# A change to a kernel

A Trainium2 kernel in raw Bass. Each change is traced through the code before it is run; then its result is given, and at the end why.

## The inputs

The reference program's inputs, by name, type and shape:

~~~text
L0_attn_x: float32 [1, 2048, 128]
L0_attn_Wq: float32 [128, 128]
L0_attn_bq: float32 [128]
L0_attn_Wk: float32 [128, 128]
L0_attn_bk: float32 [128]
L0_attn_Wv: float32 [128, 128]
L0_attn_bv: float32 [128]
L0_attn_Wo: float32 [128, 128]
L0_attn_bo: float32 [128]
L0_attn_U: float32 [8, 8]
L0_attn_V: float32 [8, 8]
L0_ffn_Wqkv: float32 [6, 128, 3072]
L0_ffn_q_scale: float32 [6, 64]
L0_ffn_k_scale: float32 [6, 64]
L0_ffn_Wo: float32 [6, 1024, 128]
L0_ffn_ln_g: float32 [6, 128]
L0_ffn_ln_b: float32 [6, 128]
L0_ffn_W1: float32 [6, 128, 682]
L0_ffn_b1: float32 [6, 682]
L0_ffn_W2: float32 [6, 341, 128]
L0_ffn_b2: float32 [6, 128]
~~~

## The kernel

This version passes the check below. Parts that the changes do not touch are left out, as marked.

~~~python
from contextlib import ExitStack
import numpy as np
import concourse.bass as bass
from concourse import mybir
F32 = mybir.dt.float32
BF16 = mybir.dt.bfloat16
F32R = mybir.dt.float32r
ALU = mybir.AluOpType
ACT = mybir.ActivationFunctionType
AX = mybir.AxisListType
P = 128
T = 2048
NT = T // P
CH = 512
NC = T // CH
# ... lines 16 to 19 left out
MAXROW = len(PAIRS) * HD
STACK = 64
VC = 32
DEPTH = 6
DH = 64
INNER = H * DH
WIN = 32
NP = H // 2
FF = int(P * 4 * 2 / 3)
FM = -(-FF // P)
FL = FF - (FM - 1) * P
NEG = -1.0e30
def tables():
# ... lines 33 to 36 left out
    base = (half.astype(np.float64) + 0.4 * DH) / (1.4 * DH)
    base = np.concatenate([base, base])
    local = (np.arange(T) % P - P // 2) / (WIN // 2)
    scale = base[None, :] ** local[:, None]
# ... lines 41 to 43 left out
    rot = np.stack([8.0 * lay(cos * scale), 8.0 * lay(sin * scale), lay(cos / scale), lay(sin / scale)], 1)
    carry = np.tile(base ** (P / (WIN // 2)), 2)[:, None]
# ... lines 46 to 49 left out
    ident = np.eye(P)
    f = lambda a: np.ascontiguousarray(a, dtype=np.float32)
    return {"rot": f(rot), "carry": f(carry), "mask": f(mask), "ident": f(ident)}
# ... lines 53 to 58 stand in the diff
EVERY = 5
CUTS = [(n, layer, slice(c, c + width)) for n, width, total in (("Wqkv", CH, 3 * INNER), ("W1", FF, 2 * FF))
        for layer in range(DEPTH) for c in range(0, total, width)]
V_BANKS = (5, 6, 7, 4)
SCALE = 1.0 / float(np.sqrt(np.float32(HD)))
SEMS = ("ld_id ld_tab ld_x0 ld_x1 ld_w ld_bd const zeroA idb lnA sqA rA_arg rA_ln rA_exp rA_fix fold_mm fold xT_mm xT skew z_mm z_hi z_rest z_mid z_sub z_low "
        "v_mm va ld_stack0 ld_stack1 ld_stack2 ld_stack3 sc_mm sc_max nm_max nm_T nm_part ld_max0 ld_max1 pr_mm E_out0 E_out1 E_out2 pv o_ev "
        "ld_o0 ld_o1 ld_cut cut st_cut "
        "ld_wqkv0 ld_wqkv1 ld_wqkv2 ld_wo ld_mask mask zeroB ld_gains0 ld_gains1 ld_w1 ld_w2 ld_cols0 ld_cols1 ld_rot0 ld_rot1 "
        "q_out k_out v_out qT_out0 qT_out1 kT_out0 kT_out1 oT_out y_out mean_out var_out up_out0 up_out1 up_out2 down_out att_out fin_out "
        "x_hi x_lo proj0 proj1 proj2 sq0 sq1 ss0 ss1 rB_arg rB_ln rB_exp rB_sq rB_t rB_f rB_r "
# ... lines 70 to 76 stand in the diff
    def wait_ge(self, sem, count):
        if count > self.top.get(sem.name, 0):
            self.e.wait_ge(sem, count)
# ... lines 80 to 100 stand in the diff
       "finish": "fin_out"}
def bank_users():
    users, last = {}, {}
    def take(stage, unit):
        if unit is not None:
            of = BANKS[stage][unit % 2]
            users[stage, unit] = [last[b] for b in of if b in last]
# ... lines 108 to 114 stand in the diff
        take("output", tile(u - 5))
# ... lines 116 to 130 stand in the diff
    for u in range(H * NT + AHEAD):
        for c in range(NC):
            if u >= AHEAD:
# ... lines 134 to 139 left out
def memory(nc, ctx, d):
# ... lines 141 to 144 left out
    m.x_rows = d["x"].rearrange("a (i p) d -> p (a i) d", p=P)
    def sb(c, n, shape, dt=F32):
        return c.enter_context(nc.sbuf_tensor(n, shape, dt))
    def ps(c, n, shape, dt=F32):
        return c.enter_context(nc.psum_tensor(n, shape, dt))
    m.stream = [sb(ctx, f"stream{i}", [P, T + 1]) for i in range(2)]
# ... lines 151 to 153 left out
    m.ones = sb(ctx, "ones", [P, P])
    m.carry = sb(ctx, "carry", [P, 1])
    m.mask_bf = sb(ctx, "mask_bf", [P, 2, NP, 2 * WIN], BF16)
    with ExitStack() as a:
# ... lines 158 to 176 left out
        m.PT = [sb(a, f"PT{i}", [P, CH]) for i in range(NPT)]
        m.w_raw_b, m.w_cut_b = sb(a, "w_raw_b", [P, CH]), sb(a, "w_cut_b", [P, 2, CH], F32R)
        m.o_h = [sb(a, f"o_h{i}", [P, CH]) for i in range(2)]
        m.S_ps = [ps(a, f"S_ps{i}", [P, 2, CH]) for i in range(2)]
        m.E_ps = [ps(a, f"E_ps{i}", [P, CH]) for i in range(3)]
        m.O_ps = ps(a, "O_ps", [P, CH])
        m.banks = [m.S_ps[0][:, 0, :], m.S_ps[0][:, 1, :], m.S_ps[1][:, 0, :], m.S_ps[1][:, 1, :], m.E_ps[0][:, :],
                   m.E_ps[1][:, :], m.E_ps[2][:, :], m.O_ps[:, :]]
    with ExitStack() as b:
        m.w_1 = sb(b, "w_1", [P, 2, 2 * FF], F32R)
        m.rot = [sb(b, f"rot{i}", [P, 4, DH]) for i in range(2)]
        m.x_cut = [sb(b, f"x_cut{i}", [P, 2, P], F32R) for i in range(2)]
        m.w_2, m.b_1, m.cols = sb(b, "w_2", [P, FM, P]), [sb(b, f"b_1{i}", [P, 2, FM]) for i in range(2)], [
            sb(b, f"cols{i}", [P, 3]) for i in range(2)]
# ... lines 191 to 204 left out
        m.mxB = sb(b, "mxB", [P, 3, H])
        m.o_T = sb(b, "o_T", [P, NP, P])
        m.xl, m.xl_cut = sb(b, "xl", [P, CH]), sb(b, "xl_cut", [P, 2, CH], F32R)
# ... lines 208 to 216 stand in the diff
    return m
def stack_rows(h, size):
    return slice(64 * (h % 2), 64 * (h % 2) + size)
def rows_of(h):
    return slice(h * HD, (h + 1) * HD)
def place(u):
    layer, i = divmod(u, NT)
    return layer, i, slice(i * P, (i + 1) * P)
def chunk_cols(g, skew=0):
    return slice(g * CH + skew, (g + 1) * CH + skew)
def mlp_width(k):
    return P if k < FM - 1 else FL
# ... lines 229 to 241 left out
class Banks:
    def __init__(self, m, s):
        self.m, self.s = m, s
    def one(self, stage, unit):
        b, = BANKS[stage][unit % 2]
        return self.m.ps[b // 2][:, b % 2, :]
    def two(self, stage, unit):
        return self.m.ps[BANKS[stage][unit % 2][0] // 2][:, :, :]
    def wait_free(self, w, stage, unit):
        for had, n in self.m.users[stage, unit]:
            w.wait_ge(self.s[OUT[had]], n + 1 - (CHUNKS - NC if had == "finish" else 0))
def wait_part_a(w, s):
    w.wait_ge(s["skew"], 2 * NC)
# ... lines 255 to 265 left out
def sync_a(e, w, m, s, d):
    for i in range(2):
        half = slice(i * NT // 2, (i + 1) * NT // 2)
        e.dma_start(m.x_tok[:, half, :], m.x_rows[:, half, :]).then_inc(s[f"ld_x{i}"], 16)
# ... lines 270 to 279 left out
    def stack(h):
        sl, base = h // 2 % 2, 64 * (h % 2)
        w.wait_ge(s["pr_mm"], 64 * (h - 3))
        w.wait_ge(s["zeroA"], 11)
        for part, done in enumerate(("z_hi", "z_mid", "z_low")):
# ... lines 285 to 290 left out
    def cut_weights(k):
        if 0 < k <= len(CUTS):
            n, layer, c = CUTS[k - 1]
# ... lines 294 to 296 left out
        if k < len(CUTS):
            n, layer, c = CUTS[k]
# ... lines 299 to 331 left out
def sync_b(e, w, m, s, d, out_rows):
# ... lines 333 to 345 left out
    def load_w1(n):
        for k in range(FM):
            w.wait_ge(s[f"up_mm{k}"], NC * n)
        for k in range(2):
            e.dma_start(m.w_1[:, k, :].bitcast(F32), m.cut_dram["W1"][k, n]).then_inc(s["ld_w1"], 16)
    def load_w2(n):
        w.wait_ge(s["down_mm"], NC * n)
        e.dma_start(m.w_2[:, 0:FM - 1, :], d["W2"][n][0:(FM - 1) * P, :].rearrange("(k p) n -> p k n", p=P)).then_inc(s["ld_w2"], 16)
        e.dma_start(m.w_2[0:FL, FM - 1, :], d["W2"][n][(FM - 1) * P:FF, :]).then_inc(s["ld_w2"], 16)
    def load_cols(n):
        b, cols, b_1, sem = d["b1"][n], m.cols[n % 2], m.b_1[n % 2], s[f"ld_cols{n % 2}"]
        w.wait_ge(s["down_out"], NC * (n - 1))
        for i in range(2):
            for k in range(FM):
                o, r = i * FF + k * P, mlp_width(k)
                e.dma_start(b_1[0:r, i, k:k + 1], b[o:o + r].rearrange("(p o) -> p o", o=1)).then_inc(sem, 16)
        for i, nme in enumerate(("ln_g", "ln_b", "b2")):
            e.dma_start(cols[:, i:i + 1], d[nme][n].rearrange("(p o) -> p o", o=1)).then_inc(sem, 16)
# ... lines 364 to 384 left out
    def load_sums():
        e.dma_start(m.sums[:, :], m.l_dram.rearrange("h (k c) -> (h k) c", k=P // H)).then_inc(s["ld_sums"], 16)
    def store_sums():
        w.wait_ge(s["sums_rec"], 1)
        e.dma_start(m.r_dram.rearrange("h (k c) -> (h k) c", k=P // H), m.sums[:, :]).then_inc(s["st_sums"], 16)
    def load_dense(g):
        w.wait_ge(s["st_sums"], 16)
        w.wait_ge(s["att_norm"], g)
        w.wait_ge(s["att_mm"], g)
        e.dma_start(m.y_part[:, :], m.y_dram[:, chunk_cols(g)]).then_inc(s["ld_att"], 16)
# ... lines 395 to 406 stand in the diff
    load_gains(0)
    load_sums()
# ... lines 409 to 415 stand in the diff
        if 0 < n < DEPTH and i == 0:
            load_qkv(n, 0)
        if tile(x - 3) is not None:
            shift_v(x - 3)
        if x == 8:
            store_sums()
# ... lines 422 to 428 stand in the diff
            load_wo(n)
# ... lines 430 to 436 stand in the diff
        if 0 < n < DEPTH and i == 0:
            load_qkv(n, 1)
        n, i = divmod(x - 7, NT)
        if 0 < n < DEPTH and i == 0:
            load_w1(n)
        n, i = divmod(x - 0, NT)
# ... lines 443 to 445 left out
            move_probs(x - 3)
        n, i = divmod(x, NT)
        if 0 <= n < DEPTH - 1 and i == NT // 2:
# ... lines 449 to 455 stand in the diff
        w.wait_ge(s["const"], 1 + i)
        e.memset(m.stream[i][64:P, 0:1], 0.0).then_inc(s["const"], 1)
    w.wait_ge(s["const"], 3)
    e.memset(m.bdV[:, :], 0.0).then_inc(s["zeroA"], 1)
    e.memset(m.bdU[:, :], 0.0).then_inc(s["zeroA"], 1)
    for h in range(4):
        rows = slice(64 * (h % 2) + 32, 64 * (h % 2) + STACK)
        w.wait_ge(s["zeroA"], 2 * h + 2)
        e.memset(m.QS[h // 2][rows, :], 0.0).then_inc(s["zeroA"], 1)
        w.wait_ge(s["zeroA"], 2 * h + 3)
        e.memset(m.KS[h // 2][rows, :], 1.0).then_inc(s["zeroA"], 1)
    w.wait_ge(s["zeroA"], 10)
    e.memset(m.va[:, :, :, :], 1.0).then_inc(s["zeroA"], 1)
    for g in range(NC):
        w.wait_ge(s["xT"], g + 1)
        w.wait_ge(s["zeroA"], 11)
        w.wait_ge(s["skew"], 2 * g)
        e.tensor_copy(m.stream[0][0:64, chunk_cols(g)], m.xn_T[0:64, chunk_cols(g)]).then_inc(s["skew"], 1)
        w.wait_ge(s["skew"], 2 * g + 1)
        e.tensor_copy(m.stream[0][64:P, chunk_cols(g, 1)], m.xn_T[64:P, chunk_cols(g)]).then_inc(s["skew"], 1)
    w.wait_ge(s["skew"], 2 * NC)
    for k, (n, layer, c) in enumerate(CUTS):
# ... lines 478 to 481 left out
        e.tensor_copy(hi, raw).then_inc(s["cut"], 1)
        w.wait_ge(s["cut"], 2 * k + 1)
        e.tensor_tensor(lo, raw, hi, ALU.subtract).then_inc(s["cut"], 1)
def gpsimd_b(e, w, m, s):
    view = lambda a: a.rearrange("p (h d) -> p h d", h=H)
    def low_x(u):
        if u is None:
            return
        layer, i, c = place(u)
        w.wait_ge(s["x_hi"], u + 1)
        e.tensor_tensor(m.x_cut[u % 2][:, 1, :], m.stream[0][:, c], m.x_cut[u % 2][:, 0, :], ALU.subtract).then_inc(s["x_lo"], 1)
    def scale_probs(u):
# ... lines 494 to 497 left out
        e.tensor_tensor(pb[:, :, :, :], pb[:, :, :, :],
                        m.mxB[:, 2, :].unsqueeze(1).unsqueeze(3).to_broadcast([P, 2, H, WIN]), ALU.mult).then_inc(s["pnorm"], 1)
    def rotary(u):
        if u is None:
            return
        layer, st = u // NT, u % 2
        w.wait_ge(s[f"ld_rot{st}"], 16 * (u // 2 + 1))
        w.wait_ge(s[f"ld_gains{layer % 2}"], 96 * (layer // 2 + 1))
# ... lines 506 to 509 left out
        e.tensor_tensor(m.rt[st][:, :, :], m.rot[st][:, :, :], m.gains[layer % 2][:, :, :], ALU.mult).then_inc(s["rt"], 1)
# ... lines 511 to 562 left out
def scalar_a(e, w, m, s, d):
# ... lines 564 to 579 left out
    def high_part(i, g):
        n = "qk"[i]
        w.wait_ge(s["z_mm"], NC * i + g + 1)
        e.activation(m.zp[n][:, 0, chunk_cols(g)], m.banks[(5 + NC * i + g) % 8], ACT.Identity,
                     bias=m.b_z["b" + n][:, 0:1]).then_inc(s["z_hi"], 1)
# ... lines 585 to 596 left out
        bank = m.banks[V_BANKS[g]]
# ... lines 598 to 620 left out
def scalar_b(e, w, m, s):
    banks = Banks(m, s)
# ... lines 623 to 629 left out
    def root_estimate(u):
# ... lines 631 to 638 left out
        e.activation(r[2][:, :], r[1][:, :], ACT.Exp, scale=-0.5).then_inc(s["rB_exp"], 1)
        w.wait_ge(s["rB_exp"], u + 1)
        e.activation(r[1][:, :], r[2][:, :], ACT.Square).then_inc(s["rB_sq"], 1)
    def turned_q(u, hf):
        if u is None:
            return
        bank = banks.one(f"q_turn{hf}", u).rearrange("p (a b) -> p a b", b=P)
        w.wait_ge(s[f"turn0{hf}"], u + 1)
        w.wait_ge(s["score_mm"], u)
        e.activation(m.q_T[:, 4 * hf:4 * hf + 4, :], bank, ACT.Copy).then_inc(s[f"qT_out{hf}"], 1)
    def turned_k(u, hf):
        if u is None:
            return
        bank = banks.one(f"k_turn{hf}", u).rearrange("p (a b) -> p a b", b=P)
        w.wait_ge(s[f"turn1{hf}"], u + 1)
        w.wait_ge(s["score_mm"], u - 1)
        w.wait_ge(s["zeroB"], 2)
        e.activation(m.k_T[u % 2][:, 4 * hf:4 * hf + 4, WIN:WIN + P], bank, ACT.Copy).then_inc(s["k_kept"], 1)
        w.wait_ge(s["score_mm"], u)
        w.wait_ge(s["ld_tab"], 16)
        e.activation(m.k_T[(u + 1) % 2][:, 4 * hf:4 * hf + 4, 0:WIN], bank[:, :, P - WIN:P], ACT.Copy,
                     scale=m.carry[:, 0:1]).then_inc(s[f"kT_out{hf}"], 1)
    def values_out(u):
# ... lines 662 to 665 left out
        e.activation(m.o_T[:, :, :].rearrange("p (g j) i -> p g (j i)", g=2), banks.two("values", u), ACT.Copy).then_inc(s["oT_out"], 1)
    def exponentials(u):
        if u is None:
            return
        pb, sc = m.pr[u % 2], banks.two("score", u).rearrange("p a (h w c) -> p (a h) w c", w=2, c=WIN)
        w.wait_ge(s["sm_max"], u + 1)
        w.wait_ge(s["pT"], u - 1)
        for h in range(H):
            a = e.activation(pb[:, :, h, :], sc[:, h, :, :], ACT.Exp, bias=m.mxB[:, 0, h:h + 1], scale=1.0)
        a.then_inc(s["smexp"], 1)
    def keep_v(u):
# ... lines 677 to 682 left out
        e.activation(m.v[u % NV][:, :].rearrange("p (a b) -> p a b", a=2), banks.two("v", u), ACT.Copy).then_inc(s["v_out"], 1)
    def high_x(u):
        if u is None:
            return
        layer, i, c = place(u)
        if layer:
            w.wait_ge(s["down_out"], (layer - 1) * NC + i // NC + 1)
        for j in range(3):
            w.wait_ge(s[f"proj{j}"], u - 1)
        e.activation(m.x_cut[u % 2][:, 0, :], m.stream[0][:, c], ACT.Copy).then_inc(s["x_hi"], 1)
# ... lines 693 to 736 stand in the diff
            w.wait_ge(s["up_out2"], c)
        if k == 1:
# ... lines 739 to 746 stand in the diff
        w.wait_ge(s["att_mm"], g + 1)
        e.activation(m.att[:, chunk_cols(g)], banks.one("att", g), ACT.Identity, bias=m.bo[:, 0:1]).then_inc(s["att_out"], 1)
    e.preload_act_table_set("natural_log_exp_and_others")
    wait_part_a(w, s)
    for u in range(FIRST, LAST):
        exponentials(tile(u - 4))
        squares(tile(u - 2), 1)
        turned_q(tile(u - 3), 0)
        turned_q(tile(u - 3), 1)
# ... lines 756 to 772 stand in the diff
def vector_a(e, w, m, s):
    mean, var = m.stat[:, 0, :], m.stat[:, 1, :]
    c, t, r = m.stat[:, 2, :], m.stat[:, 3, :], m.stat[:, 4, :]
    halves = [slice(i * NT // 2, (i + 1) * NT // 2) for i in range(2)]
    wide = lambda a: a.unsqueeze(2).to_broadcast([P, NT // 2, P])
    for i, hf in enumerate(halves):
        x = m.x_tok[:, hf, :]
        w.wait_ge(s[f"ld_x{i}"], 16)
        e.tensor_reduce(mean[:, hf], x, AX.X, ALU.add).then_inc(s["lnA"], 1)
        w.wait_ge(s["lnA"], 3 * i + 1)
        e.tensor_scalar(mean[:, hf], mean[:, hf], 1.0 / P, None, ALU.mult).then_inc(s["lnA"], 1)
        w.wait_ge(s["lnA"], 3 * i + 2)
        e.tensor_tensor(x, x, wide(mean[:, hf]), ALU.subtract).then_inc(s["lnA"], 1)
    for i, hf in enumerate(halves):
        w.wait_ge(s["sqA"], i + 1)
        e.tensor_reduce(var[:, hf], m.sq[:, hf, :], AX.X, ALU.add).then_inc(s["lnA"], 1)
    w.wait_ge(s["lnA"], 8)
    e.tensor_scalar(c, var, 1.0 / P, 1e-5, ALU.mult, ALU.add).then_inc(s["rA_arg"], 1)
    w.wait_ge(s["rA_exp"], 1)
    e.tensor_tensor(t, r, r, ALU.mult).then_inc(s["rA_fix"], 1)
    w.wait_ge(s["rA_fix"], 1)
    e.scalar_tensor_tensor(out=t, in0=t, scalar=-0.5, in1=c, op0=ALU.mult, op1=ALU.mult).then_inc(s["rA_fix"], 1)
    w.wait_ge(s["rA_fix"], 2)
    e.scalar_tensor_tensor(out=r, in0=t, scalar=1.5, in1=r, op0=ALU.add, op1=ALU.mult).then_inc(s["rA_fix"], 1)
    w.wait_ge(s["rA_fix"], 3)
    for i, hf in enumerate(halves):
        e.tensor_tensor(m.sq[:, hf, :], m.x_tok[:, hf, :], wide(r[:, hf]), ALU.mult).then_inc(s["lnA"], 1)
    for i, n in enumerate(("Wq", "Wk", "Wv")):
        w.wait_ge(s["fold_mm"], i + 1)
        e.tensor_scalar(m.w_z[n][:, :], m.banks[i + 1][:, 0:P], SCALE if i == 0 else 1.0, None, ALU.mult).then_inc(s["fold"], 1)
    for i, n in enumerate(("bq", "bk")):
        w.wait_ge(s["fold_mm"], i + 4)
        e.tensor_scalar(m.b_z[n][:, :], m.banks[i + 4][:, 0:1], SCALE if i == 0 else 1.0, None, ALU.mult).then_inc(s["fold"], 1)
# ... lines 806 to 812 left out
    e.tensor_tensor(m.bo[:, :], m.bo[:, :], m.banks[0][:, 0:1], ALU.add).then_inc(s["fold"], 1)
    def high_rest(i, g):
        n, c = "qk"[i], chunk_cols(g)
        w.wait_ge(s["z_hi"], NC * i + g + 1)
        e.scalar_tensor_tensor(out=m.z[n][:, c], in0=m.banks[(5 + NC * i + g) % 8], scalar=m.b_z["b" + n][:, 0:1],
                               in1=m.zp[n][:, 0, c], op0=ALU.add, op1=ALU.subtract).then_inc(s["z_rest"], 1)
    def low_part(i, g):
        n, c = "qk"[i], chunk_cols(g)
        w.wait_ge(s["z_mid"], NC * i + g + 1)
        e.tensor_tensor(m.z[n][:, c], m.z[n][:, c], m.zp[n][:, 1, c], ALU.subtract).then_inc(s["z_sub"], 1)
# ... lines 823 to 853 left out
def vector_b(e, w, m, s):
    banks = Banks(m, s)
# ... lines 856 to 870 left out
    def rotate_cos(u, i):
# ... lines 872 to 878 left out
        e.tensor_tensor(view(m.tcs[u % 2][i][:, :]), raw, wide(m.rt[u % 2][:, 2 * i, :], DH), ALU.mult).then_inc(s[f"rot{n}_c"], 1)
    def rotate_sin(u, i):
# ... lines 881 to 888 left out
        e.tensor_tensor(ts[:, :, 0:half], raw[:, :, half:DH], wide(sn[:, 0:half], half), ALU.mult).then_inc(s[f"rot{n}_s"], 1)
        e.tensor_tensor(ts[:, :, half:DH], raw[:, :, 0:half], wide(sn[:, half:DH], half), ALU.mult).then_inc(s[f"{n}_out"], 1)
    def wait_x(layer, g):
        if layer:
            w.wait_ge(s["down_out"], (layer - 1) * NC + g + 1)
# ... lines 894 to 900 left out
    def maxima(u):
# ... lines 902 to 905 left out
        e.tensor_reduce(m.mxB[:, 0, :], banks.two("score", u).rearrange("p a (b c) -> p (a b) c", c=2 * WIN), AX.X, ALU.max,
                        negate=True).then_inc(s["sm_max"], 1)
    def prob_sums(u):
# ... lines 909 to 911 left out
        e.tensor_reduce(m.mxB[:, 1, :], m.pr[u % 2][:, :, :, :].rearrange("p w h c -> p h w c"), AX.XY, ALU.add).then_inc(s["sm_sum"], 1)
# ... lines 913 to 918 left out
    def residual_1(u):
        if u is None:
            return
        layer, i, c = place(u)
        o, bank = slice(c.start + 1, c.stop + 1), banks.one("output", u)
        w.wait_ge(s["y_mm"], u + 1)
        wait_x(layer, i // NC)
        wait_x(layer, min(i // NC + 1, NC - 1))
        e.tensor_tensor(m.stream[1][0:64, c], bank[0:64, 0:P], m.stream[0][0:64, c], ALU.add)
        e.tensor_tensor(m.stream[1][64:P, o], bank[64:P, 0:P], m.stream[0][64:P, o], ALU.add).then_inc(s["y_out"], 1)
# ... lines 929 to 1008 stand in the diff
    def dense_norm(g):
        if g is None:
            return
        w.wait_ge(s["ld_att"], 16 * (H + 1) * (g + 1))
        e.tensor_tensor(m.y_part[:, :], m.y_part[:, :], m.r_part[:, :], ALU.mult).then_inc(s["att_norm"], 1)
    wait_part_a(w, s)
    w.wait_ge(s["ld_mask"], 16)
# ... lines 1016 to 1048 stand in the diff
    for i, n in enumerate(("Wq", "Wk", "Wv")):
        e.matmul(m.banks[1 + i][:, 0:P], m.w_raw[n][:, :], m.bdV[:, :], start=True, stop=True).then_inc(s["fold_mm"], 1)
    for i, n in enumerate(("bq", "bk", "bv")):
        e.matmul(m.banks[4 + i][:, 0:1], m.bdV[:, :], m.b_col[n][:, :], start=True, stop=True).then_inc(s["fold_mm"], 1)
# ... lines 1053 to 1063 left out
    for i, n in enumerate(("Wq", "Wk")):
        for g in range(NC):
# ... lines 1066 to 1068 left out
            e.matmul(m.banks[(5 + NC * i + g) % 8], m.w_z[n][:, :], m.xn_T[:, chunk_cols(g)], start=True, stop=True).then_inc(s["z_mm"], 1)
    for g in range(NC):
        bank = m.banks[V_BANKS[g]]
        w.wait_ge(s["z_rest"], 2 * NC if g == NC - 1 else g + 1)
        for j in range(4):
            i, c = 4 * g + j, slice(j * P, (j + 1) * P)
            mm = e.matmul(bank[:, c], m.xn_T[:, i * P:(i + 1) * P], m.w_z["Wv"][:, :], start=(j == 0), stop=True, skip_group_check=True)
        mm.then_inc(s["v_mm"], 1)
    w.wait_ge(s["z_rest"], NC)
    turns = ExpTurns(m, s)
    def scores(h, i, hf):
        n, sl, rows = (h * NT + i) * 2 + hf, h // 2 % 2, stack_rows(h, MAXROW)
        w.wait_ge(s[f"ld_stack{h % 4}"], 32 * len(PAIRS) * (h // 4 + 1))
        w.wait_ge(s["sc_max"], n - 1)
        for c in range(2):
            k = (2 * hf + c) * CH
            mm = e.matmul(m.S_ps[n % 2][:, c, :], m.QS[sl][rows, i * P:(i + 1) * P], m.KS[sl][rows, k:k + CH],
                          start=True, stop=True)
        mm.then_inc(s["sc_mm"], 1)
    def probs(h, j, c):
        n, sl, rows = (h * NT + j) * NC + c, h // 2 % 2, stack_rows(h, STACK)
# ... lines 1090 to 1121 left out
def tensor_b(e, w, m, s):
    banks = Banks(m, s)
    def cut_product(bank, left, right):
        e.matmul(bank, left[0], right[0], start=True, stop=False)
        e.matmul(bank, left[0], right[1], start=False, stop=False)
        return e.matmul(bank, left[1], right[0], start=False, stop=True)
    def project(u, which):
        if u is None:
            return
        bank, xc = banks.two("qkv"[which], u), m.x_cut[u % 2]
# ... lines 1132 to 1135 left out
        for hf in range(2):
            o = which * INNER + hf * CH
            mm = cut_product(bank[:, hf, :], [xc[:, k, :] for k in range(2)], [m.w_qkv[:, k, o:o + CH] for k in range(2)])
        mm.then_inc(s[f"proj{which}"], 1)
    def turn(u, i, hf):
# ... lines 1141 to 1143 left out
        bank = banks.one(name, u).rearrange("p (a b) -> p a b", b=P)
# ... lines 1145 to 1149 left out
        t.then_inc(s[f"turn{i}{hf}"], 1)
    def score(u):
        if u is None:
            return
        bank, kt = banks.two("score", u).rearrange("p a (b c) -> p a b c", c=2 * WIN), m.k_T[u % 2]
# ... lines 1155 to 1163 left out
        for p in range(NP):
            for par in range(2):
                r = slice(DH * par, DH * (par + 1))
                for q in range(P // WIN):
                    mm = e.matmul(bank[WIN * q:WIN * (q + 1), par, p, :], m.q_T[r, p, WIN * q:WIN * (q + 1)],
                                  kt[r, p, WIN * q:WIN * q + 2 * WIN], start=False, stop=True, skip_group_check=True)
        mm.then_inc(s["score_mm"], 1)
    def values(u):
        if u is None:
            return
        bank = banks.two("values", u).rearrange("p g (j a b i) -> p (g j) a b i", a=2, b=2, i=WIN)
# ... lines 1175 to 1178 left out
        for j in range(NP):
            for b, v in enumerate((m.vs[u % 2], m.v[u % NV])):
                for par in range(2):
                    at, d = slice(DH * par, DH * (par + 1)), (2 * j + par) * DH
                    mm = e.matmul(bank[at, j, :, b, :], v[:, d:d + DH], m.xy[u % 2][:, b, :, par * NP + j, :],
                                  start=(b == 0 and j % (NP // 2) == 0), stop=True, skip_group_check=True)
        mm.then_inc(s["pv_mm"], 1)
    def output(u):
        if u is None:
            return
        bank = banks.one("output", u)
# ... lines 1190 to 1192 left out
        for p in range(NP):
            mm = e.matmul(bank[:, 0:P], m.w_o[:, p, :], m.o_T[:, p, :], start=(p == 0), stop=(p == NP - 1))
        mm.then_inc(s["y_mm"], 1)
# ... lines 1196 to 1232 stand in the diff
            return
        w.wait_ge(s["att_norm"], g + 1)
        banks.wait_free(w, "att", g)
        e.matmul(banks.one("att", g), m.w_out[:, :], m.y_part[:, :], start=True, stop=True).then_inc(s["att_mm"], 1)
    def finish(c):
# ... lines 1238 to 1252 stand in the diff
        output(tile(u - 5))
# ... lines 1254 to 1268 stand in the diff
        s = {n: ctx.enter_context(nc.semaphore(n)) for n in SEMS}
        block = ctx.enter_context(nc.Block())
        @block.sync
# ... lines 1272 to 1314 left out
~~~

## The check

Each version is built for the chip and then run in the instruction-level simulator with its race detector on. The run must end, and the outputs must be finite and agree with the reference within bounds. A version can fail by a data race, a semaphore race, a deadlock, NaN or inf, wrong values, a read of memory that it has not written, or a refusal by the build. The simulator fills memory that was never written with NaN and refuses most reads of bytes that still belong to an earlier tile.

## Change 1, to the kernel above

~~~diff
--- before.py
+++ after.py
@@ -53,6 +53,7 @@
 END = DEPTH * NT
 CHUNKS = DEPTH * NC
 FIRST, LAST = 0, END + 17
+CLOSE = END + 4
 AHEAD = NT + 3
 NPT = 8
 NV = 4
@@ -70,7 +71,7 @@
         "rt rotq_c rotq_s rotq q_scaled rotk_c rotk_s rotk k_scaled turn00 turn01 turn10 turn11 k_kept "
         "score_mm sm_max smexp sm_sum sm_rec pnorm pT shift0 shift1 moved0 moved1 pv_mm y_mm "
         "mean_mm lnsq var_mm rL_ln rL_exp rL_sq rL_fix rL_x ln_x xl_hi xl_gain xl_lo up_mm0 up_mm1 up_mm2 gelu0 gelu1 gelu2 down_mm "
-        "ld_sums sums_rec st_sums ld_att att_norm att_mm ld_x_c fin_sum fin_T st_out").split()
+        "ld_sums sums_rec st_sums ld_att att_norm att_mm ld_x_c0 ld_x_c1 fin_sum fin_T st_out").split()
 class Waiter:
     def __init__(self, e):
         self.e, self.top = e, {}
@@ -80,21 +81,38 @@
             self.top[sem.name] = count
 def tile(x):
     return x if 0 <= x < END else None
-def chunk(x):
+def piece(x):
+    if x == END - 2:
+        return CHUNKS - 1
+    if x == END - 1:
+        return CHUNKS
     c, r = divmod(x - 3, 4)
-    return c if r == 0 and 0 <= c < CHUNKS else None
+    return c if r == 0 and 0 <= c < CHUNKS - 1 else None
+def up_piece(x):
+    if piece(x) == CHUNKS - 2:
+        return None
+    return CHUNKS - 2 if piece(x - 1) == CHUNKS - 2 else piece(x)
+def chunk_of(p):
+    return min(p, CHUNKS - 1)
+def part_of(p):
+    return slice(0, CH) if p < CHUNKS - 1 else slice(0, CH // 2) if p == CHUNKS - 1 else slice(CH // 2, CH)
+def piece_cols(p, skew=0):
+    part, base = part_of(p), chunk_of(p) % NC * CH + skew
+    return slice(base + part.start, base + part.stop)
+def tiles_done(p):
+    return 4 * chunk_of(p) + part_of(p).stop // P
 def dense_turn(x):
     g, r = divmod(x - 22, 8)
     return g if r == 0 and 0 <= g < NC else None
 def late(x):
-    c = chunk(x)
-    return c if c is not None and c >= CHUNKS - NC else None
+    p = piece(x)
+    return p if p is not None and p >= CHUNKS - NC else None
 BANKS = {"q": ((4, 5), (4, 5)), "k": ((2, 3), (2, 3)), "v": ((0, 1), (4, 5)),
          "q_turn0": ((4,), (4,)), "q_turn1": ((1,), (5,)), "k_turn0": ((6,), (6,)),
          "k_turn1": ((0,), (7,)), "values": ((6, 7), (6, 7)), "output": ((7,), (7,)),
          "score": ((0, 1), (0, 1)), "mean": ((7,), (7,)), "var": ((4,), (4,)),
          "up0": ((4, 5), (4, 5)), "up1": ((2, 3), (2, 3)), "up2": ((6, 7), (6, 7)),
-         "down": ((6,), (6,)), "att": ((7,), (5,)), "finish": ((7,), (7,))}
+         "down": ((6,), (6,)), "att": ((7,), (5,)), "finish": ((4,), (4,))}
 OUT = {"q": "q_out", "k": "k_out", "v": "v_out", "q_turn0": "qT_out0", "q_turn1": "qT_out1", "k_turn0": "kT_out0", "k_turn1": "kT_out1",
        "values": "oT_out", "output": "y_out", "score": "smexp",
        "mean": "mean_out", "var": "var_out", "up0": "up_out0", "up1": "up_out1", "up2": "up_out2", "down": "down_out", "att": "att_out",
@@ -108,7 +126,6 @@
             last.update({b: (stage, unit) for b in of})
     for u in range(FIRST, LAST):
         take("score", tile(u - 3))
-        take("finish", late(u - 12))
         take("q", tile(u - 1))
         take("values", tile(u - 5))
         take("k", tile(u - 1))
@@ -116,15 +133,16 @@
         take("k_turn0", tile(u - 2))
         take("q_turn0", tile(u - 2))
         take("q_turn1", tile(u - 2))
-        take("mean", chunk(u - 5))
+        take("mean", piece(u - 5))
         take("k_turn1", tile(u - 2))
         take("v", tile(u - 1))
-        take("up0", chunk(u - 8))
-        take("up2", chunk(u - 8))
-        take("var", chunk(u - 6))
-        take("down", chunk(u - 10))
+        take("var", piece(u - 6))
+        take("up0", up_piece(u - 8))
+        take("up2", up_piece(u - 8))
+        take("down", piece(u - 10))
         take("att", dense_turn(u))
-        take("up1", chunk(u - 8))
+        take("up1", up_piece(u - 8))
+        take("finish", late(u - 12))
     return users
 def exp_turns():
     e = {}
@@ -208,9 +226,10 @@
         m.lnb, m.lnv, m.lnr = sb(b, "lnb", [P, CH]), sb(b, "lnv", [P, CH]), sb(b, "lnr", [P, CH])
         m.hid = sb(b, "hid", [P, FM, CH])
         m.gel = [sb(b, f"gel{i}", [P, CH]) for i in range(2)]
-        m.x_c = sb(b, "x_c", [P, CH // P, P])
+        m.x_c = [sb(b, "x_c", [P, CH // P, P])]
         m.sums, m.y_part, m.r_part = sb(b, "sums", [P, H * T // P]), sb(b, "y_part", [P, CH]), sb(b, "r_part", [P, CH])
         m.att = sb(b, "att", [P, T])
+        m.x_c.append(m.y_part[:, :].rearrange("p (j f) -> p j f", f=P))
         m.ps = [ps(b, f"B_ps{i}", [P, 2, CH]) for i in range(4)]
     m.e_turn = exp_turns()
     m.users = bank_users()
@@ -395,12 +414,15 @@
         for h in range(H):
             e.dma_start(m.r_part[rows_of(h), :], m.r_dram[h:h + 1, chunk_cols(g)].to_broadcast([HD, CH])).then_inc(s["ld_att"], 16)
     def load_x(g):
-        w.wait_ge(s["st_out"], 16 * g)
-        e.dma_start(m.x_c[:, :, :], m.x_rows[:, 4 * g:4 * g + 4, :]).then_inc(s["ld_x_c"], 16)
+        w.wait_ge(s["att_mm"], NC)
+        w.wait_ge(s["st_out"], 16 * (g - 1))
+        e.dma_start(m.x_c[g % 2][:, :, :], m.x_rows[:, 4 * g:4 * g + 4, :]).then_inc(s[f"ld_x_c{g % 2}"], 16)
     def store_out(c):
-        g = c % NC
+        g, pt = c - (CHUNKS - NC), part_of(c)
+        k = pt.start // P, pt.stop // P
+        rows = 4 * min(g, NC - 1)
         w.wait_ge(s["fin_out"], g + 1)
-        e.dma_start(out_rows[:, 4 * g:4 * g + 4, :], m.x_c[:, :, :]).then_inc(s["st_out"], 16)
+        e.dma_start(out_rows[:, rows + k[0]:rows + k[1], :], m.x_c[min(g, NC - 1) % 2][:, k[0]:k[1], :]).then_inc(s["st_out"], 16)
     wait_part_a(w, s)
     e.dma_start(m.lnb[:, 0:4 * WIN], d["mask"].rearrange("p a b -> p (a b)")).then_inc(s["ld_mask"], 16)
     load_rot(0)
@@ -409,7 +431,7 @@
     load_w1(0)
     load_w2(0)
     load_cols(0)
-    for x in range(min(0, -1), END + 12):
+    for x in range(min(0, -1), END + 13):
         if 0 < x < END:
             load_rot(x)
         n, i = divmod(x - 0, NT)
@@ -422,7 +444,7 @@
         if dense_turn(x + 4) is not None:
             load_dense(dense_turn(x + 4))
         c = late(x - 8)
-        if c is not None:
+        if c is not None and c < CHUNKS:
             load_x(c % NC)
         n, i = divmod(x - 4, NT)
         if 0 < n < DEPTH and i == 0:
@@ -430,7 +452,7 @@
         n, i = divmod(x - 9, NT)
         if 0 < n < DEPTH and i == 0:
             load_w2(n)
-        c = late(x - 11)
+        c = late(x - 12)
         if c is not None:
             store_out(c)
         n, i = divmod(x - 0, NT)
@@ -449,7 +471,7 @@
             load_gains(n + 1)
         if 0 < n < DEPTH and i == 0:
             load_cols(n)
-    w.wait_ge(s["st_out"], 16 * NC)
+    w.wait_ge(s["st_out"], 16 * (NC + 1))
 def gpsimd_a(e, w, m, s):
     e.memset(m.ones[:, :], 1.0 / P).then_inc(s["const"], 1)
     for i in range(2):
@@ -693,44 +715,49 @@
     def deviation_squares(c):
         if c is None:
             return
+        pt = part_of(c)
         w.wait_ge(s["mean_out"], c + 1)
-        w.wait_ge(s["rL_fix"], c)
-        e.activation(m.lnb[:, :], m.xl[:, :], ACT.Square).then_inc(s["lnsq"], 1)
+        w.wait_ge(s["rL_fix"], chunk_of(c))
+        e.activation(m.lnb[:, pt], m.xl[:, pt], ACT.Square).then_inc(s["lnsq"], 1)
     def ln_root_estimate(c):
         if c is None:
             return
+        pt = part_of(c)
         w.wait_ge(s["var_out"], c + 1)
-        e.activation(m.lnb[:, :], m.lnv[:, :], ACT.Ln).then_inc(s["rL_ln"], 1)
+        e.activation(m.lnb[:, pt], m.lnv[:, pt], ACT.Ln).then_inc(s["rL_ln"], 1)
         w.wait_ge(s["rL_ln"], c + 1)
-        w.wait_ge(s["ln_x"], c)
-        e.activation(m.lnr[:, :], m.lnb[:, :], ACT.Exp, scale=-0.5).then_inc(s["rL_exp"], 1)
+        w.wait_ge(s["ln_x"], chunk_of(c))
+        e.activation(m.lnr[:, pt], m.lnb[:, pt], ACT.Exp, scale=-0.5).then_inc(s["rL_exp"], 1)
         w.wait_ge(s["rL_exp"], c + 1)
-        e.activation(m.lnb[:, :], m.lnr[:, :], ACT.Square).then_inc(s["rL_sq"], 1)
+        e.activation(m.lnb[:, pt], m.lnr[:, pt], ACT.Square).then_inc(s["rL_sq"], 1)
     def high_ln(c):
         if c is None:
             return
+        pt = part_of(c)
         w.wait_ge(s["ln_x"], c + 1)
-        n = c // NC
+        n = chunk_of(c) // NC
         cols = m.cols[n % 2]
         w.wait_ge(s[f"ld_cols{n % 2}"], 144 * (n // 2 + 1))
         for k in range(FM):
-            w.wait_ge(s[f"up_mm{k}"], c)
-        e.activation(m.xl_cut[:, 0, :], m.xl[:, :], ACT.Identity, bias=cols[:, 1:2], scale=cols[:, 0:1]).then_inc(s["xl_hi"], 1)
+            w.wait_ge(s[f"up_mm{k}"], chunk_of(c))
+        e.activation(m.xl_cut[:, 0, pt], m.xl[:, pt], ACT.Identity, bias=cols[:, 1:2], scale=cols[:, 0:1]).then_inc(s["xl_hi"], 1)
     def scale_shift(c):
         if c is None:
             return
-        cols = m.cols[c // NC % 2]
+        pt = part_of(c)
+        cols = m.cols[chunk_of(c) // NC % 2]
         w.wait_ge(s["xl_hi"], c + 1)
-        e.activation(m.xl[:, :], m.xl[:, :], ACT.Identity, bias=cols[:, 1:2], scale=cols[:, 0:1]).then_inc(s["xl_gain"], 1)
+        e.activation(m.xl[:, pt], m.xl[:, pt], ACT.Identity, bias=cols[:, 1:2], scale=cols[:, 0:1]).then_inc(s["xl_gain"], 1)
     def gelu_table(c):
-        if c is not None:
+        if c is not None and c < CHUNKS:
             e.preload_act_table_set("gelu_and_others")
     def root_table(c):
-        if c is not None:
+        if c is not None and c < CHUNKS - 1:
             e.preload_act_table_set("natural_log_exp_and_others")
     def gelu(c, k):
         if c is None:
             return
+        pt = part_of(c)
         r = mlp_width(k)
         w.wait_ge(s[f"up_mm{k}"], c + 1)
         if k == 0:
@@ -739,8 +766,8 @@
             w.wait_ge(s["up_out1"], c)
         if k == 2:
             w.wait_ge(s["up_out0"], c + 1)
-        e.activation(m.gel[k % 2][0:r, :], banks.two(f"up{k}", c)[0:r, 0, :], ACT.Gelu,
-                     bias=m.b_1[c // NC % 2][0:r, 1, k:k + 1]).then_inc(s[f"gelu{k}"], 1)
+        e.activation(m.gel[k % 2][0:r, pt], banks.two(f"up{k}", c)[0:r, 0, pt], ACT.Gelu,
+                     bias=m.b_1[chunk_of(c) // NC % 2][0:r, 1, k:k + 1]).then_inc(s[f"gelu{k}"], 1)
     def dense_output(g):
         if g is None:
             return
@@ -756,17 +783,17 @@
         turned_k(tile(u - 3), 0)
         turned_k(tile(u - 3), 1)
         keep_v(tile(u - 2))
-        deviation_squares(chunk(u - 6))
-        high_ln(chunk(u - 8))
-        ln_root_estimate(chunk(u - 7))
+        deviation_squares(piece(u - 6))
+        high_ln(piece(u - 8))
+        ln_root_estimate(piece(u - 7))
         dense_output(dense_turn(u - 1))
-        gelu_table(chunk(u - 9))
-        gelu(chunk(u - 9), 0)
+        gelu_table(up_piece(u - 9))
+        gelu(up_piece(u - 9), 0)
         high_x(tile(u))
-        gelu(chunk(u - 9), 1)
-        gelu(chunk(u - 9), 2)
-        root_table(chunk(u - 9))
-        scale_shift(chunk(u - 8))
+        gelu(up_piece(u - 9), 1)
+        gelu(up_piece(u - 9), 2)
+        root_table(up_piece(u - 9))
+        scale_shift(piece(u - 8))
         root_estimate(tile(u - 2))
         squares(tile(u - 1), 0)
         values_out(tile(u - 5))
@@ -929,80 +956,87 @@
     def deviation(c):
         if c is None:
             return
+        pt = part_of(c)
         w.wait_ge(s["mean_mm"], c + 1)
-        w.wait_ge(s["xl_lo"], c)
-        e.tensor_tensor(m.xl[:, :], m.stream[1][:, chunk_cols(c % NC)], banks.one("mean", c),
+        w.wait_ge(s["xl_lo"], chunk_of(c))
+        e.tensor_tensor(m.xl[:, pt], m.stream[1][:, piece_cols(c)], banks.one("mean", c)[:, pt],
                         ALU.subtract).then_inc(s["mean_out"], 1)
     def add_epsilon(c):
         if c is None:
             return
+        pt = part_of(c)
         w.wait_ge(s["var_mm"], c + 1)
-        w.wait_ge(s["ln_x"], c)
-        e.tensor_scalar(m.lnv[:, :], banks.one("var", c), 1e-5, None, ALU.add).then_inc(s["var_out"], 1)
+        w.wait_ge(s["ln_x"], chunk_of(c))
+        e.tensor_scalar(m.lnv[:, pt], banks.one("var", c)[:, pt], 1e-5, None, ALU.add).then_inc(s["var_out"], 1)
     def first_scale(c):
         if c is None:
             return
+        pt = part_of(c)
         w.wait_ge(s["rL_exp"], c + 1)
         w.wait_ge(s["lnsq"], c + 1)
-        e.tensor_tensor(m.xl[:, :], m.xl[:, :], m.lnr[:, :], ALU.mult).then_inc(s["rL_x"], 1)
+        e.tensor_tensor(m.xl[:, pt], m.xl[:, pt], m.lnr[:, pt], ALU.mult).then_inc(s["rL_x"], 1)
     def ln_root_slope(c):
         if c is None:
             return
+        pt = part_of(c)
         w.wait_ge(s["rL_sq"], c + 1)
-        e.scalar_tensor_tensor(out=m.lnv[:, :], in0=m.lnb[:, :], scalar=-0.5, in1=m.lnv[:, :], op0=ALU.mult,
+        e.scalar_tensor_tensor(out=m.lnv[:, pt], in0=m.lnb[:, pt], scalar=-0.5, in1=m.lnv[:, pt], op0=ALU.mult,
                                op1=ALU.mult).then_inc(s["rL_fix"], 1)
     def ln_root_fix(c):
         if c is None:
             return
+        pt = part_of(c)
         w.wait_ge(s["rL_x"], c + 1)
         w.wait_ge(s["rL_fix"], c + 1)
-        e.scalar_tensor_tensor(out=m.xl[:, :], in0=m.lnv[:, :], scalar=1.5, in1=m.xl[:, :], op0=ALU.add,
+        e.scalar_tensor_tensor(out=m.xl[:, pt], in0=m.lnv[:, pt], scalar=1.5, in1=m.xl[:, pt], op0=ALU.add,
                                op1=ALU.mult).then_inc(s["ln_x"], 1)
     def low_ln(c):
         if c is None:
             return
+        pt = part_of(c)
         w.wait_ge(s["xl_gain"], c + 1)
         for k in range(FM):
-            w.wait_ge(s[f"up_mm{k}"], c)
-        e.tensor_tensor(m.xl_cut[:, 1, :], m.xl[:, :], m.xl_cut[:, 0, :], ALU.subtract).then_inc(s["xl_lo"], 1)
+            w.wait_ge(s[f"up_mm{k}"], chunk_of(c))
+        e.tensor_tensor(m.xl_cut[:, 1, pt], m.xl[:, pt], m.xl_cut[:, 0, pt], ALU.subtract).then_inc(s["xl_lo"], 1)
     def gated(c, k):
         if c is None:
             return
-        r, bank = mlp_width(k), banks.two(f"up{k}", c)
+        r, bank, pt = mlp_width(k), banks.two(f"up{k}", c), part_of(c)
         w.wait_ge(s[f"gelu{k}"], c + 1)
-        w.wait_ge(s["down_mm"], c)
-        e.scalar_tensor_tensor(out=m.hid[0:r, k, :], in0=bank[0:r, 1, :], scalar=m.b_1[c // NC % 2][0:r, 0, k:k + 1],
-                               in1=m.gel[k % 2][0:r, :], op0=ALU.add, op1=ALU.mult).then_inc(s[f"up_out{k}"], 1)
+        w.wait_ge(s["down_mm"], chunk_of(c))
+        e.scalar_tensor_tensor(out=m.hid[0:r, k, pt], in0=bank[0:r, 1, pt], scalar=m.b_1[chunk_of(c) // NC % 2][0:r, 0, k:k + 1],
+                               in1=m.gel[k % 2][0:r, pt], op0=ALU.add, op1=ALU.mult).then_inc(s[f"up_out{k}"], 1)
     def residual_2(c):
         if c is None:
             return
-        layer, g = divmod(c, NC)
-        bank, cols = banks.one("down", c), m.cols[layer % 2]
+        layer, g = divmod(chunk_of(c), NC)
+        bank, cols = banks.one("down", c)[:, part_of(c)], m.cols[layer % 2]
         w.wait_ge(s["down_mm"], c + 1)
         w.wait_ge(s["x_hi"], layer * NT + min(4 * g + 4, NT - 1) + 1)
         w.wait_ge(s["x_lo"], layer * NT + min(4 * g + 4, NT - 1) + 1)
-        w.wait_ge(s["y_out"], 4 * c + 4)
-        e.scalar_tensor_tensor(out=m.stream[0][0:64, chunk_cols(g)], in0=bank[0:64, :], scalar=cols[0:64, 2:3],
-                               in1=m.stream[1][0:64, chunk_cols(g)], op0=ALU.add, op1=ALU.add)
-        e.scalar_tensor_tensor(out=m.stream[0][64:P, chunk_cols(g, 1)], in0=bank[64:P, :], scalar=cols[64:P, 2:3],
-                               in1=m.stream[1][64:P, chunk_cols(g, 1)], op0=ALU.add,
+        w.wait_ge(s["y_out"], tiles_done(c))
+        e.scalar_tensor_tensor(out=m.stream[0][0:64, piece_cols(c)], in0=bank[0:64, :], scalar=cols[0:64, 2:3],
+                               in1=m.stream[1][0:64, piece_cols(c)], op0=ALU.add, op1=ALU.add)
+        e.scalar_tensor_tensor(out=m.stream[0][64:P, piece_cols(c, 1)], in0=bank[64:P, :], scalar=cols[64:P, 2:3],
+                               in1=m.stream[1][64:P, piece_cols(c, 1)], op0=ALU.add,
                                op1=ALU.add).then_inc(s["down_out"], 1)
     def final_sum(c):
         if c is None:
             return
-        g = c % NC
-        ac = m.att[:, chunk_cols(g)]
+        g = c - (CHUNKS - NC)
+        ac = m.att[:, piece_cols(c)]
         w.wait_ge(s["down_out"], c + 1)
-        w.wait_ge(s["att_out"], g + 1)
-        e.tensor_tensor(ac[0:64, :], ac[0:64, :], m.stream[0][0:64, chunk_cols(g)], ALU.add)
-        e.tensor_tensor(ac[64:P, :], ac[64:P, :], m.stream[0][64:P, chunk_cols(g, 1)], ALU.add).then_inc(s["fin_sum"], 1)
+        w.wait_ge(s["att_out"], min(g, NC - 1) + 1)
+        e.tensor_tensor(ac[0:64, :], ac[0:64, :], m.stream[0][0:64, piece_cols(c)], ALU.add)
+        e.tensor_tensor(ac[64:P, :], ac[64:P, :], m.stream[0][64:P, piece_cols(c, 1)], ALU.add).then_inc(s["fin_sum"], 1)
     def final_add(c):
         if c is None:
             return
-        xc = m.x_c[:, :, :]
-        w.wait_ge(s["fin_T"], c % NC + 1)
-        w.wait_ge(s["ld_x_c"], 16 * (c % NC + 1))
-        e.tensor_tensor(xc, banks.one("finish", c).rearrange("p (j f) -> p j f", f=P), xc, ALU.add).then_inc(s["fin_out"], 1)
+        g, pt = c - (CHUNKS - NC), part_of(c)
+        xc = m.x_c[min(g, NC - 1) % 2][:, pt.start // P:pt.stop // P, :]
+        w.wait_ge(s["fin_T"], g + 1)
+        w.wait_ge(s[f"ld_x_c{min(g, NC - 1) % 2}"], 16 * (min(g, NC - 1) // 2 + 1))
+        e.tensor_tensor(xc, banks.one("finish", c)[:, pt].rearrange("p (j f) -> p j f", f=P), xc, ALU.add).then_inc(s["fin_out"], 1)
     def sums_reciprocal():
         w.wait_ge(s["ld_sums"], 16)
         e.reciprocal(m.sums[:, :], m.sums[:, :]).then_inc(s["sums_rec"], 1)
@@ -1016,33 +1050,40 @@
     e.tensor_copy(m.mask_bf[:, :, :, :], m.lnb[:, 0:4 * WIN].rearrange("p (a b) -> p a b", a=2).unsqueeze(2).to_broadcast(
         [P, 2, NP, 2 * WIN])).then_inc(s["mask"], 1)
     for u in range(FIRST, LAST):
-        gated(chunk(u - 9), 2)
-        final_sum(late(u - 11))
-        ln_root_slope(chunk(u - 7))
+        gated(up_piece(u - 9), 2)
+        if u <= CLOSE:
+            ln_root_slope(piece(u - 7))
         maxima(tile(u - 3))
         rotate_cos(tile(u - 1), 0)
         square_sums(tile(u - 1), 0)
         rotate_sin(tile(u - 1), 0)
-        ln_root_fix(chunk(u - 7))
+        if u <= CLOSE:
+            ln_root_fix(piece(u - 7))
         residual_1(tile(u - 5))
         prob_sums(tile(u - 3))
-        low_ln(chunk(u - 8))
+        final_sum(late(u - 11))
+        low_ln(piece(u - 8))
         rotate_cos(tile(u - 1), 1)
         prob_reciprocals(tile(u - 3))
         rotate_sin(tile(u - 1), 1)
         if u == 6:
             sums_reciprocal()
         dense_norm(dense_turn(u))
-        final_add(late(u - 11))
         square_sums(tile(u - 1), 1)
         root_argument(tile(u - 1))
-        gated(chunk(u - 8), 0)
-        gated(chunk(u - 8), 1)
-        deviation(chunk(u - 5))
-        add_epsilon(chunk(u - 6))
+        deviation(piece(u - 5))
+        add_epsilon(piece(u - 6))
+        gated(up_piece(u - 8), 0)
+        gated(up_piece(u - 8), 1)
+        final_add(late(u - 12))
         blocks(tile(u - 3))
-        residual_2(chunk(u - 10))
-        first_scale(chunk(u - 6))
+        if u >= CLOSE:
+            first_scale(piece(u - 6))
+            ln_root_slope(piece(u - 6))
+            ln_root_fix(piece(u - 6))
+        residual_2(piece(u - 10))
+        if u < CLOSE:
+            first_scale(piece(u - 6))
 def tensor_a(e, w, m, s):
     w.wait_ge(s["ld_w"], 128)
     w.wait_ge(s["ld_bd"], 512)
@@ -1196,37 +1237,37 @@
     def mean(c):
         if c is None:
             return
-        layer, g = divmod(c, NC)
-        w.wait_ge(s["y_out"], 4 * c + 4)
+        w.wait_ge(s["y_out"], tiles_done(c))
         banks.wait_free(w, "mean", c)
-        e.matmul(banks.one("mean", c), m.ones[:, :], m.stream[1][:, chunk_cols(g)], start=True,
+        e.matmul(banks.one("mean", c)[:, part_of(c)], m.ones[:, :], m.stream[1][:, piece_cols(c)], start=True,
                  stop=True).then_inc(s["mean_mm"], 1)
     def variance(c):
         if c is None:
             return
+        pt = part_of(c)
         w.wait_ge(s["lnsq"], c + 1)
         banks.wait_free(w, "var", c)
-        e.matmul(banks.one("var", c), m.ones[:, :], m.lnb[:, :], start=True, stop=True).then_inc(s["var_mm"], 1)
+        e.matmul(banks.one("var", c)[:, pt], m.ones[:, :], m.lnb[:, pt], start=True, stop=True).then_inc(s["var_mm"], 1)
     def up_product(c, k):
         if c is None:
             return
-        bank, r = banks.two(f"up{k}", c), mlp_width(k)
+        bank, r, pt = banks.two(f"up{k}", c), mlp_width(k), part_of(c)
         w.wait_ge(s["xl_lo"], c + 1)
-        w.wait_ge(s["ld_w1"], 32 * (c // NC + 1))
+        w.wait_ge(s["ld_w1"], 32 * (chunk_of(c) // NC + 1))
         banks.wait_free(w, f"up{k}", c)
         for hf, o in ((0, FF + k * P), (1, k * P)):
-            mm = cut_product(bank[0:r, hf, :], [m.w_1[:, i, o:o + r] for i in range(2)], [m.xl_cut[:, i, :] for i in range(2)])
+            mm = cut_product(bank[0:r, hf, pt], [m.w_1[:, i, o:o + r] for i in range(2)], [m.xl_cut[:, i, pt] for i in range(2)])
         mm.then_inc(s[f"up_mm{k}"], 1)
     def down_product(c):
         if c is None:
             return
         for k in range(FM):
             w.wait_ge(s[f"up_out{k}"], c + 1)
-        w.wait_ge(s["ld_w2"], 32 * (c // NC + 1))
+        w.wait_ge(s["ld_w2"], 32 * (chunk_of(c) // NC + 1))
         banks.wait_free(w, "down", c)
         for k in range(FM):
             r = mlp_width(k)
-            mm = e.matmul(banks.one("down", c), m.w_2[0:r, k, :], m.hid[0:r, k, :], start=(k == 0), stop=(k == FM - 1))
+            mm = e.matmul(banks.one("down", c)[:, part_of(c)], m.w_2[0:r, k, :], m.hid[0:r, k, part_of(c)], start=(k == 0), stop=(k == FM - 1))
         mm.then_inc(s["down_mm"], 1)
     def dense_output(g):
         if g is None:
@@ -1238,15 +1279,14 @@
         if c is None:
             return
         bank = banks.one("finish", c).rearrange("p (j f) -> p j f", f=P)
-        w.wait_ge(s["fin_sum"], c % NC + 1)
+        w.wait_ge(s["fin_sum"], c - (CHUNKS - NC) + 1)
         banks.wait_free(w, "finish", c)
-        for j in range(CH // P):
-            o = c % NC * CH + j * P
+        for j in range(part_of(c).start // P, part_of(c).stop // P):
+            o = chunk_of(c) % NC * CH + j * P
             t = e.transpose(bank[:, j, :], m.att[:, o:o + P], m.ident[:, :])
         t.then_inc(s["fin_T"], 1)
     for u in range(FIRST, LAST):
         score(tile(u - 3))
-        finish(late(u - 12))
         project(tile(u - 1), 0)
         values(tile(u - 5))
         project(tile(u - 1), 1)
@@ -1254,15 +1294,16 @@
         turn(tile(u - 2), 1, 0)
         turn(tile(u - 2), 0, 0)
         turn(tile(u - 2), 0, 1)
-        mean(chunk(u - 5))
+        mean(piece(u - 5))
         turn(tile(u - 2), 1, 1)
         project(tile(u - 1), 2)
-        up_product(chunk(u - 8), 0)
-        up_product(chunk(u - 8), 2)
-        variance(chunk(u - 6))
-        down_product(chunk(u - 10))
+        variance(piece(u - 6))
+        up_product(up_piece(u - 8), 0)
+        up_product(up_piece(u - 8), 2)
+        down_product(piece(u - 10))
         dense_output(dense_turn(u))
-        up_product(chunk(u - 8), 1)
+        up_product(up_piece(u - 8), 1)
+        finish(late(u - 12))
 def build(nc, d, out):
     with ExitStack() as ctx:
         m = memory(nc, ctx, d)
~~~

### Trace

1. Diff in order.
 - `CLOSE = END + 4` = 100. Semaphore `ld_x_c` becomes `ld_x_c0`/`ld_x_c1`.
 - `chunk` becomes `piece`, with `up_piece`, `chunk_of`, `part_of`, `piece_cols`, `tiles_done`. `late` now counts pieces.
 - `BANKS["finish"]` goes from 7 to 4. `bank_users` moves finish to the end and var before up0.
 - `x_c` becomes a list whose second entry is a view of `y_part`.
 - `load_x`, `store_out`, the sync range and the final `st_out` count change.
 - Scalar, vector and tensor stages work on column parts `pt`, with table guards.
 - Vector: `final_sum` and `final_add` move, deviation and epsilon precede gated, and the root steps move from u = 100 on.
 - Tensor: variance precedes up, finish comes last.

2. Index functions. END = 96, CHUNKS = 24. `piece(3)`=0, `piece(87)`=21, `piece(91)`=22, `piece(94)`=23 (columns 0:256 of chunk 23), `piece(95)`=24 (256:512). `up_piece(91)` is None, `up_piece(92)`=22, `up_piece(94)`=23, `up_piece(95)`=24. Each piece occurs once, so counts c+1 run from 1 to 25. Below piece 22 nothing shifts, so first and middle trips keep their thresholds (piece 0: mean at u=8, up at u=11).

3. Stream columns. `mean(23)` at u=99 waits `y_out` >= 94. It reads stream[1] columns 1536:1792. `residual_1(94)` may be writing lower 1792 and up, upper 1793 and up: disjoint. Upper column 1536 comes from tile 91. `residual_2(23)` touches upper 1537:1793, whose last column tile 93 wrote. Its `x_hi` and `x_lo` waits are 96, so every cut read of stream[0] is over. Disjoint throughout.

4. Do the half-chunk buffers collide with piece 22? `deviation(23)` (vector u=99) waits `xl_lo` >= 23, met by `low_ln(22)` earlier in that trip. `deviation(24)` at u=100 writes only the other half. `deviation_squares` waits `rL_fix` >= 23, freeing lnb; lnr and lnv wait `ln_x` >= 23. `high_ln(23)` waits all three `up_mm` >= 23, hence up(22) at tensor u=100. `gated(24, k)` needs `down_mm` >= 23, and down(23) reads only the first half of hid. gel[0] for `gelu(24,0)` waits `up_out2` >= 24. No overlap is left.

5. Root steps around CLOSE. Piece 22: first_scale at u=97 (u < CLOSE), slope and fix at u=98. Piece 23: x=94 gives u=100, the `u >= CLOSE` block. Piece 24: u=101. At u=100 the upper slope call gets `piece(93)` = None, and at 101 it is skipped. None is dropped or doubled.

6. Deadlock at u=100? Vector: `residual_1(95)`, `deviation(24)`, `add_epsilon(23)`, `gated(22,0)`, `gated(22,1)`, then the root steps of 23. The gated calls wait for scalar u=101, where `deviation_squares(24)` needs `mean_out` 25 and `ln_root_estimate(23)` needs `var_out` 24; both are issued before gated. Tensor u=100 puts `variance(23)` ahead of up0(22), so `add_epsilon(23)` is served. up2(22) waits `mean_out` 25 for bank 7, also earlier. The moved lines close this circle.

7. u=101 to 103. Vector 101: `gated(22,2)`, `add_epsilon(24)`, root of 24, `residual_2(22)`. The root waits scalar 102's estimate, behind `high_ln(23)`, which needs `ln_x` 24 from vector 100. Vector 102: `low_ln(23)`, then `gated(23,0)` waits scalar 103, behind `high_ln(24)` needing `ln_x` 25 from vector 101. Vector 103: `gated(23,2)`, `low_ln(24)` on `xl_gain` 25 (end of scalar 103, after `gelu(23,2)`, which needs `up_out0` 24 from vector 102), then `gated(24,0)` on scalar 104. Every wait points to something issued without it.

8. PSUM. Bank 4 in tail order: finish(21) at 99, var(23) at 100 on `fin_out` >= 21+1-20 = 2, up0(22) on `var_out` 24, var(24) on `up_out0` 23, up0(23) on `var_out` 25, up0(24) on `up_out0` 24, finish(22) on `up_out0` 25, finish(23) on `fin_out` 3, finish(24) on `fin_out` 4. Bank 7: mean(23), values(95), output(95), mean(24). Bank 6: up2(24), down(23) on `up_out2` 25, down(24) on `down_out` 24. A `start=True` on 256 columns clears written bits for the whole bank, as the Trainium skill's PSUM page states, but the data stays and each earlier half is a completed group already evacuated. Taking order matches issue order. The bank waits inside `project` and `values` are left out.

9. Earlier finishes. finish(20) is at tensor u=95 and waits `fin_sum` 1 (vector 94) and `up_out0` 22 from `gated(21,0)`, ahead of `final_add(20)` in vector 95. q(95) at u=96 has finish(20) in its users. Sync at x=95 holds `move_probs(92)` behind `store_out(20)`, hence behind `final_add(20)`. That needs scalar 96 up to `gelu(21,1)`, whose `exponentials(92)` waits `pT` >= 91 only; tensor 95 uses `values(90)`, with its move at x=93. No circle in printed lines; the gpsimd loop is left out.

10. Output buffers. Loads occur at x = 91, 95, 99, 102; stores at 95, 99, 103, 106, 107, inside the range ending at 108. load_x(2) waits `st_out` 16 when only store 0 was issued. load_x(3) waits 32 with only stores 0 and 1 issued, so another transfer's partial increments, which the Trainium skill's DMA page warns of, cannot fill either count. The end waits 80 = all five. `ld_x_c0` counts 16, 32 and `ld_x_c1` 16, 32; the second load of each follows a store that followed the first load's consumer.

11. Alias with `y_part`. Writers are `load_dense` and `dense_norm`, reader the att matmul. `w.wait_ge(s["att_mm"], NC)` precedes load_x, and dense turns end at u=46. Shape [P,4,128] equals [P,512]. The stores of pieces 23 and 24 take blocks 0:2 and 2:4 of one buffer, disjoint.

12. Tables. At u=101 `root_table(22)` restores the log/exp set (22 < 23) before `ln_root_estimate(24)` at 102. `gelu_table(23)` loads at 103, piece 24 keeps it, and the root load is skipped. Only Gelu and Identity follow; the ScalarE page puts identity in every set.

13. Final values. `final_sum(23)` at 105 waits `down_out` 24 and `att_out` 4; `final_sum(24)` at 106. Transposes take blocks 0,1 then 2,3 with o = 1536 + 128j, matching `out_rows` 12:14 and 14:16. Names and space: one more semaphore, no new SBUF. Whether left-out lines still call `chunk` cannot be seen.

14. Weighing. No fault was found. The riskiest spots are the circle at u=100, closed by deviation and epsilon standing before gated with variance before up, and the `y_part` alias, closed by `att_mm` >= 4. A leftover risk sits in unseen gpsimd waits. The forecast is that the version passes.

Verdict before the run: it passes the check (chance of passing: 85 in 100).

### Result

The version passed the check. It also gave the right result on a Trainium2 chip.

## Why change 1 passed

A near version deadlocked:

~~~text
DeadlockException: Deadlock detected!
simulate(): machine quiescent with 45 timeline(s) still parked — deadlock:
  core 0 I-13569: parked on SemWait { wait: SyncWait { sync_type: semaphore, id: 176, ant_name: Some("up_out0"), wait_mode: sem_ge_imm, wait_value: Some(22), wait_reg: None }, receive_overhead_ns: 8 }
  core 0 I-19089: parked on SemWait { wait: SyncWait { sync_type: semaphore, id: 253, ant_name: Some("fin_T"), wait_mode: sem_ge_imm, wait_value: Some(1), wait_reg: None }, receive_overhead_ns: 11 }
[cut]
~~~

From that version to this one:

~~~diff
--- before.py
+++ after.py
@@ -1074,7 +1074,7 @@
         deviation(piece(u - 5))
         add_epsilon(piece(u - 6))
-        final_add(late(u - 12))
         gated(up_piece(u - 8), 0)
         gated(up_piece(u - 8), 1)
+        final_add(late(u - 12))
         blocks(tile(u - 3))
         if u >= CLOSE:
~~~

The easiest place to break is vector trip u = 95. This version puts "finish" on bank 4, where `take("up0", up_piece(u - 8))` precedes `take("finish", late(u - 12))`. So tensor's `finish(20)` waits for `up_out0` >= 22, the evacuation of up0 piece 21. Only `gated(21, 0)`, in vector trip 95, makes that increment. The same trip holds `final_add(20)`, which waits for `fin_T` >= 1, and that comes only from `finish(20)`.

Vector issues in order, so the position of `final_add(late(u - 12))` decides. Here it stands after both `gated(up_piece(u - 8), ...)` calls: `up_out0` reaches 22, the transposes run, and `final_add(20)` proceeds.

The near version had it before them. Vector then parked on `fin_T` >= 1 while tensor parked on `up_out0` >= 22, a count that the parked vector stream owed. The two printed lines show these two conditions, I-19089 and I-13569. The message does not name the engines. In the code the wait for `fin_T` is vector's `final_add(20)`, but `up_out0` >= 22 is awaited both by tensor's `finish(20)` and by scalar's `gelu(21, 2)`, so I-13569 may be either; both are owed by `gated(21, 0)`. The rule comes from the code: a wait must not precede, on its own in-order queue, the increment that its producer needs. The chip run of the passing version agrees; the near version on a chip is not run.

The trace in hindsight. The forecast was right. Step 9 decided it: `finish(20)` needs `up_out0` 22 from `gated(21,0)`, "ahead of `final_add(20)` in vector 95", and the near version's message shows a wait for that `up_out0` count beside the `fin_T` wait of `final_add(20)`, which step 9 did not name. Step 14 ranked the u = 100 order and the `y_part` alias as riskiest and did not name this spot. Steps 8, 9 and 13 left doubts over unprinted lines: bank waits in `project` and `values`, the gpsimd loop, and remaining uses of `chunk`. The pass settles them for the simulator, and the chip run gave the right result.

To carry over. When a stage moves to another PSUM bank or its call moves within a trip, find the bank's previous user and, where the engine that evacuates that user is also the moved stage's consumer, check that the evacuation of that user is issued, on the consumer's in-order queue, before the consumer's wait for the moved stage.
